# A change to a kernel

A Trainium2 kernel in raw Bass. Each change is traced through the code before it is run; then its result is given, and at the end why.

## The inputs

From the reference program:

~~~python
kernel_name = 'mk_adaln_d1_jaxref_r8_c17eb3'
~~~

The reference program's inputs, by name, type and shape:

~~~text
L0_attn_x: float32 [2, 512, 256]
L0_attn_Wq: float32 [256, 256]
L0_attn_Wk: float32 [256, 256]
L0_attn_Wv: float32 [256, 256]
L0_attn_Wo: float32 [256, 256]
L0_attn_conv_w: float32 [256, 1, 4]
L0_attn_conv_b: float32 [256]
L0_attn_Wig: float32 [256, 256]
L0_attn_big: float32 [256]
L0_attn_Wog: float32 [256, 256]
L0_attn_bog: float32 [256]
L0_attn_Wg: float32 [256, 16]
L0_attn_bg: float32 [16]
L0_attn_vnw: float32 [16]
L0_attn_vnb: float32 [16]
L0_attn_mnw: float32 [16]
L0_attn_mnb: float32 [16]
L0_attn_gnw: float32 [256]
L0_attn_gnb: float32 [256]
L0_attn_ln1w: float32 [256]
L0_attn_ln1b: float32 [256]
L0_attn_ln2w: float32 [256]
L0_attn_ln2b: float32 [256]
L0_attn_Wgate: float32 [256, 1024]
L0_attn_Wval: float32 [256, 1024]
L0_attn_Wout: float32 [1024, 256]
L0_ffn_gate_weight: float32 [16, 256]
L0_ffn_gate_up_weights: float32 [16, 352, 256]
L0_ffn_down_weights: float32 [16, 256, 176]
L0_ffn_shared_gate_up: float32 [704, 256]
L0_ffn_shared_down: float32 [256, 352]
L0_c: float32 [2, 256]
L0_wmod: float32 [256, 1536]
~~~

## The kernel

This version passes the check below. Parts that the changes do not touch are left out, as marked.

~~~python
import concourse.bass as bass
from concourse import mybir
from contextlib import ExitStack
FP32 = mybir.dt.float32
FP32R = mybir.dt.float32r
ALU = mybir.AluOpType
ACT = mybir.ActivationFunctionType
AX = mybir.AxisListType
P = 128
NB = 2
T = 512
C = 256
KC = C // P
NT = T // P
NH, HD = 16, 16
KCONV = 4
PAD = KCONV - 1
FF = 1024
NF = FF // P
NE, FE = 16, 176
NG = NE + 1
HIDDEN = NE * FE + 2 * FE
NM = -(-HIDDEN // P)
WM = 2 * KC * P + C
TOPK = 4
EPS = 1e-5
LN_HALF = -0.6931471805599453
COLS = ["ln1w", "ln1b", "cw0", "cw1", "cw2", "cw3", "cb", "big", "bg", "bog", "gnw", "gnb", "ln2w", "ln2b"]
ONCE = ["vnw", "vnb", "mnw", "mnb"]
NPAR = 2 * len(COLS) + len(ONCE)
MATS = ["q", "k", "ig", "v", "ga", "og", "o"]
LOG_SET, SILU_SET = "natural_log_exp_and_others", "silu_and_others"
LEAD = 8
NQ = NM + LEAD
SLOTS = 4
NCH_FF, NCH_OUT = 4, 2
NR = NE * FE // P
GATES = 3
ORDER = [NR, NR + 1, *range(6), NR + 2, *range(6, NR)]
def tile_of(q):
    return ORDER[q % NM]
def step_of(b, i):
    return i + LEAD * b
def gated_tile(b, i):
    return tile_of(step_of(b, i)) < NR
def gate_number(b, i):
    return sum(gated_tile(b, j) for j in range(i))
def gate_pieces(t):
    edges = sorted({t * P, (t + 1) * P, *(e * FE for e in range(NE + 1) if t * P < e * FE < (t + 1) * P)})
    return [(a // FE, a - t * P, b - t * P) for a, b in zip(edges, edges[1:])]
TENSOR_PLAN = """
    shift.0 shift.1 modulation.0 modulation.1 t1.0 q.0 t1.1 k.0 q.1 k.1 v.0 ig.0 ga.0 ssk.0 og.0 v.1 ssv.0 ig.1
    ga.1 u.0 ssk.1 mem.0 og.1 oc.0 vo.0 ssv.1 wo.0 tw.0 u.1 mem.1 oc.1 t2.0 vo.1 up.0.0 wo.1 up.0.1 tw.1
    down.0.0 up.0.2 down.0.1 up.0.3 down.0.2 up.0.4 down.0.3 t2.1 up.0.5 down.0.4 up.0.6 down.0.5 up.0.7
    down.0.6 down.0.7 up.1.0 tm.0 up.1.1 down.1.0 up.1.2 down.1.1 up.1.3 down.1.2 up.1.4 t3.0 down.1.3 up.1.5
    logits.0 down.1.4 up.1.6 down.1.5 up.1.7 wt.0 down.1.6 down.1.7 tm.1 eup.0.0 eup.0.1 edown.0.0 eup.0.2
    edown.0.1 eup.0.3 edown.0.2 t3.1 eup.0.4 edown.0.3 eup.0.5 logits.1 edown.0.4 eup.0.6 edown.0.5 wt.1 eup.0.7
    edown.0.6
"""
SCALAR_PLAN = """
    shift.0 shift.1 wsm.0 wsm.1 gate.0 wsm.2 chunk.0 chunk.1 gate.1 h1.0 q.0 h1.1 wsm.3 wsm.4 wsm.5 wsm.6 k.0
    xconv.0 v.0 q.1 k.1 ig.0 ga.0 xconv.1 og.0 rk.0 v.1 rv.0 ig.1 ga.1 sqm.0 rm.0 og.1 sqo.0 ro.0 rk.1 gated.0
    rv.1 wo.0 chunk.2 sqm.1 rm.1 chunk.3 sqo.1 chunk.4 h2.0 ro.1 gated.1 silu.0.0 chunk.5 wo.1 hid.0.0 silu.0.1
    hid.0.1 silu.0.2 hid.0.2 silu.0.3 hid.0.3 silu.0.4 hid.0.4 silu.0.5 hid.0.5 h2.1 silu.0.6 hid.0.6 silu.0.7
    hid.0.7 acc.0 silu.1.0 hid.1.0 silu.1.1 hid.1.1 silu.1.2 hid.1.2 silu.1.3 hid.1.3 silu.1.4 hid.1.4 h3.0
    silu.1.5 hid.1.5 exp.0 ehigh.0.0 silu.1.6 hid.1.6 silu.1.7 ehigh.0.1 hid.1.7 acc.1 ehigh.0.2 esilu.0.0
    ehid.0.0 ehigh.0.3 esilu.0.1 ehid.0.1 ehigh.0.4 esilu.0.2 ehid.0.2 ehigh.0.5 esilu.0.3 ehid.0.3 ehigh.0.6
    esilu.0.4 h3.1 ehid.0.4 ehigh.0.7 esilu.0.5 exp.1 ehid.0.5 ehigh.0.8 esilu.0.6 ehid.0.6 ehigh.0.9 esilu.0.7
    ehid.0.7
"""
VECTOR_PLAN = """
    var0.0 var0.1 scaled0.0 shifted.0 var1.0 scaled0.1 shifted.1 var1.1 hn1.0 vsum scaled modc hn1.1 h1lo.0
    modg.0 modg.1 h1lo.1 conv.0.0 conv.0.1 xlo.0 conv.1.0 conv.1.1 a1.0 xlo.1 gamma.0 uk.0 uv.0 mem.0 a1.1
    gamma.1 o1.0 osig.0 gated.0 uk.1 outlo.0 uv.1 wo.0 mem.1 var2.0 o1.1 osig.1 hn2.0 h2lo.0 gated.1 outlo.1
    prod.0.0 hidlo.0.0 prod.0.1 wo.1 var2.1 hidlo.0.1 prod.0.2 hidlo.0.2 prod.0.3 hidlo.0.3 hn2.1 prod.0.4
    hidlo.0.4 prod.0.5 hidlo.0.5 prod.0.6 hidlo.0.6 prod.0.7 hidlo.0.7 h2lo.1 prod.1.0 hidlo.1.0 sum3.0 gated3.0
    prod.1.1 plus_x.0 hidlo.1.1 var3.0 prod.1.2 hidlo.1.2 prod.1.3 hn3.0 hidlo.1.3 prod.1.4 hidlo.1.4 h3lo.0
    prod.1.5 lgsub.0 hidlo.1.5 topk.0 prod.1.6 hidlo.1.6 prod.1.7 hidlo.1.7 wt.0 sum3.1 gated3.1 egated.0.0
    plus_x.1 elo.0.0 var3.1 egated.0.1 elo.0.1 egated.0.2 elo.0.2 hn3.1 egated.0.3 elo.0.3 egated.0.4 h3lo.1
    elo.0.4 egated.0.5 lgsub.1 topk.1 elo.0.5 egated.0.6 elo.0.6 egated.0.7 elo.0.7 wt.1
"""
POOL_PLAN = """
    rstd.0.0 rstd.1.0 wsm.0 rstd.0.1 rstd.1.1 wsm.1 vcentre wsm.2 wsm.3 wsm.4 sqk.0 wsm.5 sqv.0 wsm.6 sqk.1
    chunk.0 chunk.1 sqq.0 sqq.1 sqv.1 chunk.2 rstd.0.2 chunk.3 chunk.4 chunk.5 rstd.1.2 rstd.0.3 elow.0 elow.1 elow.2 elow.3 rstd.1.3 elow.4 elow.5 elow.6 elow.7
"""
def plan(text):
    for step in text.split():
        name, *args = step.split(".")
        yield name, [int(a) for a in args]
def adaln_block_kernel(nc, x, cT, wmod, par, wsm, wff, wout, wgate, wmoe, sel, mats, out):
    ctx = ExitStack()
    with ctx:
        def sb(name, shape, dt=FP32):
            return ctx.enter_context(nc.sbuf_tensor(name, shape, dt))
        def sem(name):
            return ctx.enter_context(nc.semaphore(name))
        mats_sb = sb("mats_sb", [P, 3, P])
        ident, blk, cen = (mats_sb[:, i, :] for i in range(3))
        blk_eps = sb("blk_eps", [P, P])
        par_sb = sb("par_sb", [P, NPAR])
        half = sb("half", [P, NPAR])
        wg_sb = sb("wg_sb", [P, KC, NE])
        cT_sb = sb("cT_sb", [P, KC * NB])
        cs = sb("cs", [P, KC * NB])
        cB = sb("cB", [P, KC * NB, P])
        const = sb("const", [P, 6])
        mod = sb("mod", [P, NB, 4, C])
        modc = sb("modc", [P, 2 * KC, NB])
        gtmp = sb("gtmp", [P, 2, C])
        wsm_hi = sb("wsm_hi", [P, KC, len(MATS) * C], FP32R)
        wsm_lo = sb("wsm_lo", [P, KC, len(MATS) * C], FP32R)
        wff_hi = sb("wff_hi", [P, KC, 2 * FF], FP32R)
        wff_lo = sb("wff_lo", [P, KC, 2 * FF], FP32R)
        wout_hi = sb("wout_hi", [P, NF, C], FP32R)
        wout_lo = sb("wout_lo", [P, NF, C], FP32R)
        stage = sb("stage", [P, 2, 1024])
        wT = sb("wT", [NE, NB, T])
        w_rows = nc.dram_tensor("w_rows", (NB, NE, T), FP32)
        vmean = sb("vmean", [P, KC * NH])
        hm = [sb(f"hm{b}", [P, NT, C]) for b in range(NB)]
        hpad = [sb(f"hpad{b}", [P, KC, PAD + T]) for b in range(NB)]
        W = [[sb(f"w{b}_{i}", [P, KC, T]) for i in range(7)] for b in range(NB)]
        a_hi = [sb(f"a_hi{b}", [P, KC, T], FP32R) for b in range(NB)]
        a_lo = [sb(f"a_lo{b}", [P, KC, T], FP32R) for b in range(NB)]
        b_hi = [sb(f"b_hi{b}", [P, KC, T], FP32R) for b in range(NB)]
        b_lo = [sb(f"b_lo{b}", [P, KC, T], FP32R) for b in range(NB)]
        st = [sb(f"st{b}", [P, NT, 6]) for b in range(NB)]
        mv = [sb(f"mv{b}", [P, NT, 2]) for b in range(NB)]
        rr = [sb(f"rr{b}", [P, NT]) for b in range(NB)]
        top8 = [sb(f"top8{b}", [P, NT, 8]) for b in range(NB)]
        sc = [sb(f"sc{b}", [P, NT, NE + 4]) for b in range(NB)]
        rep = [sb(f"rep{b}", [P, NT, NE + 4]) for b in range(NB)]
        sums = [sb(f"sums{b}", [P, NT]) for b in range(NB)]
        wres = [sb(f"wres{b}", [P, NT, NE]) for b in range(NB)]
        gate_b = [sb(f"gate_b{b}", [P, GATES, T]) for b in range(NB)]
        PS = [ctx.enter_context(nc.psum_tensor(f"ps{i}", [P, 2, T], FP32)) for i in range(4)]
        PA = lambda b: PS[2 * b]
        PB = lambda b: PS[2 * b + 1]
        tok = lambda ps: ps[:, :, :].rearrange("p a (t c) -> p (a t) c", c=C)
        wmod_raw = [W[0][2 + i] for i in range(3)]
        wsm_raw = [W[1][3 + i] for i in range(4)]
        v_raw = wsm_raw[MATS.index("v") // 2][:, :, MATS.index("v") % 2 * C:(MATS.index("v") % 2 + 1) * C]
        def col(name, c=0, of=None):
            j = 2 * COLS.index(name) + c if name in COLS else 2 * len(COLS) + ONCE.index(name)
            return (par_sb if of is None else of)[:, j:j + 1]
        def mat(w, name, k, m):
            o = MATS.index(name) * C + m * P
            return w[:, k, o:o + P]
        f32 = lambda ap: ap.bitcast(FP32)
        S = {}
        def s(name):
            return S[name]
        for name in (
            "cT_in par_in mats_in wg_in x_again out_done "
            "cs_ready cB_ready const_ready par_half blk_eps_ready "
            "mod_shift mod_shift_sb mod_gate mod_gate_sb mod_chan modc_ready modg_ready "
            "wsm_hi_ready vsum_ready vcentred wsm_ready chunk_hi chunk_split "
            "var0 rstd0 var1 rstd1 hn_ready t1_psum h1_full h1_lo "
            "q_psum q_used sqq_ready sqk_ready sqv_ready k_psum k_used v_psum v_used conv_ready x_hi x_lo "
            "ig_psum ig_tanh ga_psum ga_tanh og_psum og_tanh a1_done gamma_ready "
            "ssk_psum rk_ready ssv_psum rv_ready u_ready uc_psum mem_ready "
            "sqm_ready ssm_psum rm_ready o1_ready oc_psum sqo_ready vo_psum ro_ready "
            "gated out_hi out_lo wo_psum wo_sb tw_psum tw_used var2 rstd2 hn2_ready t2_psum h2_full h2_lo "
            "g_psum v2_psum silu_done prod_done hid_hi hid_lo down_done acc_sb tm_psum tm_used "
            "var3 rstd3 hn3_ready t3_psum h3_full h3_lo lg_psum lg_sub exp_done wres_ready wt_psum wt_ready "
            "dve_order act_order pool_order moe_hi moe_ready msum_sb mt_psum y_ready"
# ... lines 167 to 178 left out
        CH = [("ff", i) for i in range(NCH_FF)] + [("out", i) for i in range(NCH_OUT)]
# ... lines 180 to 187 left out
        def raw_slot(j):
            return W[1][4 + j][:, :, :].rearrange("p a n -> p (a n)")[:, 0:WM]
        flat = {id(w): w[:, :, :].rearrange("p k n -> p (k n)") for w in (wsm_hi, wsm_lo)}
        def mw(w, j, o=0, n=WM):
            return flat[id(w)][:, j * WM + o:j * WM + o + n]
        def mgu(w, j, k, which):
            return mw(w, j, (2 * k + which) * P, P)
        def mdn(w, j, m):
            return mw(w, j, 2 * KC * P + m * P, P)
        block = ctx.enter_context(nc.Block())
        @block.sync
        def _(sp):
            def load_wsm(i):
                n = min(2 * C, len(MATS) * C - i * 2 * C)
                sp.dma_start(wsm_raw[i][:, :, 0:n], wsm[:, :, i * 2 * C:i * 2 * C + n]).then_inc(wsm_in[i], 16)
            def load_x(b, ready):
                sp.dma_start(tok(W[b][0]), x[b * T:(b + 1) * T, :].rearrange("(t p) c -> p t c", p=P)).then_inc(ready, 16)
            def load_wmod(i):
                sp.dma_start(wmod_raw[i][:, :, :], wmod[:, :, i * T:(i + 1) * T]).then_inc(wmod_in[i], 16)
# ... lines 207 to 211 left out
            load_x(1, x_in[1])
            load_wmod(1)
            load_wmod(2)
            load_wsm(0)
            load_wsm(1)
            load_wsm(2)
            load_wsm(3)
            sp.dma_start(wg_sb[:, :, :], wgate).then_inc(s("wg_in"), 16)
            for n, (kind, i) in enumerate(CH):
                if n >= 2:
                    sp.wait_ge(s("chunk_split"), n - 1)
                src = {"ff": lambda: wff[:, :, i * 512:(i + 1) * 512], "out": lambda: wout[:, 4 * i:4 * i + 4, :]}[kind]()
                sp.dma_start(chunk(n)[0], src).then_inc(stage_in[n % 2], 16)
            for b in range(NB):
                sp.wait_ge(s("gated"), KC * (b + 1))
                if b:
                    sp.wait_ge(s("x_again"), 16)
                load_x(b, s("x_again"))
            sp.wait_ge(s("vo_psum"), KC * NB)
            sp.wait_ge(s("o1_ready"), KC * NB)
            def load_gate(b, i):
                if not 0 <= i < NM or not gated_tile(b, i):
                    return
                n = gate_number(b, i)
                if n == 0:
                    sp.wait_ge(s("wt_ready"), b + 1)
                    sp.dma_start(w_rows[b, :, :], wT[:, b, :]).then_inc(w_rows_in[b], 16)
                    sp.wait_ge(w_rows_in[b], 16)
                if n >= GATES:
                    sp.wait_ge(s(f"mprod{b}"), n - GATES + 1)
                for e, lo, hi in gate_pieces(tile_of(step_of(b, i))):
                    sp.dma_start(gate_b[b][lo:hi, n % GATES, :],
                                 w_rows[b, e:e + 1, :].broadcast_to([hi - lo, T])).then_inc(gate_in[b][n % GATES], 16)
            for q in range(NQ):
                if q >= 2:
                    sp.wait_ge(s("moe_ready"), q - 1)
                sp.dma_start(raw_slot(q % 2), wmoe[tile_of(q), :, :]).then_inc(raw_in[q % 2], 16)
                load_gate(0, q - 1)
                load_gate(1, q - 1 - LEAD)
            load_gate(1, NM - 1)
            for b in range(NB):
                sp.wait_ge(s("y_ready"), b + 1)
                sp.dma_start(out[b * T:(b + 1) * T, :].rearrange("(t p) c -> p t c", p=P),
                             hm[b][:, :, :]).then_inc(s("out_done"), 16)
            sp.wait_ge(s("out_done"), 16 * NB)
        @block.gpsimd
        def _(pool):
            n = [0]
            def link(ins):
                ins.then_inc(s("pool_order"), 1)
                n[0] += 1
                pool.wait_ge(s("pool_order"), n[0])
            def low(lo, raw, hi):
                return nc.gpsimd.tensor_tensor(lo, raw, f32(hi), ALU.subtract)
            for i, v in enumerate((EPS, 1e-12, EPS * 1e-12, LN_HALF, 1.0, -0.5)):
                nc.gpsimd.memset(const[:, i:i + 1], v)
            for b in range(NB):
                for i in range(4):
                    nc.gpsimd.memset(sc[b][:, :, NE + i:NE + i + 1], -5.0 - i)
                last = nc.gpsimd.memset(hpad[b][:, :, 0:PAD], 0.0)
            last.then_inc(s("const_ready"), 1)
            def wsm_low(m):
                raw = wsm_raw[m // 2][:, :, (m % 2) * C:(m % 2 + 1) * C]
                pool.wait_ge(s("wsm_hi_ready"), m + 1)
                low(wsm_lo[:, :, m * C:(m + 1) * C], raw, wsm_hi[:, :, m * C:(m + 1) * C]).then_inc(s("wsm_ready"), 1)
            def centre_v():
                pool.wait_ge(s("vsum_ready"), 1)
                g = v_raw.rearrange("p k (h d) -> p k h d", d=HD)
                vm = vmean[:, :].rearrange("p (k h) -> p k h", k=KC)
                for k in range(KC):
                    last = nc.gpsimd.tensor_tensor(g[:, k], g[:, k],
                                                   vm[:, k].unsqueeze(2).broadcast_to([P, NH, HD]), ALU.subtract)
                last.then_inc(s("vcentred"), 1)
            def square(b, dst, src, given, ready):
                if b == 0:
                    pool.wait_ge(s("mod_chan"), 1)
                    pool.wait_ge(s("mod_gate"), NB)
                else:
                    pool.wait_ge(s("wsm_ready"), len(MATS))
                for c in range(KC):
                    pool.wait_ge(s(given), KC * b + c + 1)
                    nc.gpsimd.tensor_tensor(W[b][dst][:, c, :], W[b][src][:, c, :], W[b][src][:, c, :],
                                            ALU.mult).then_inc(s(ready), 1)
            def chunk_low(c):
                raw, hi, lo = chunk(c)
                pool.wait_ge(s("chunk_hi"), c + 1)
                low(lo, raw, hi).then_inc(s("chunk_split"), 1)
            def rstd(b, i):
                pool.wait_ge(s(f"var{i}"), b + 1)
                link(nc.gpsimd.tensor_scalar(rr[b][:, :], mv[b][:, :, 1], EPS, None, ALU.add))
                nc.gpsimd.tensor_tensor(rr[b][:, :], rr[b][:, :], const[:, 5:6].broadcast_to([P, NT]),
                                        ALU.pow).then_inc(s(f"rstd{i}"), 1)
            def moe_low(q):
                pool.wait_ge(s("moe_hi"), q + 1)
                low(mw(wsm_lo, q % SLOTS), raw_slot(q % 2), mw(wsm_hi, q % SLOTS)).then_inc(s("moe_ready"), 1)
            steps = {
                "sqq": lambda b: square(b, 4, 1, "q_used", "sqq_ready"),
                "sqk": lambda b: square(b, 5, 2, "k_used", "sqk_ready"),
                "sqv": lambda b: square(b, 6, 3, "v_used", "sqv_ready"),
                "wsm": wsm_low, "vcentre": centre_v, "chunk": chunk_low, "rstd": rstd, "elow": moe_low,
            }
            for name, args in plan(POOL_PLAN):
                steps[name](*args)
            for q in range(LEAD, NQ):
                moe_low(q)
        @block.scalar
        def _(act):
            n = [0]
            loaded = [None]
            def link(ins):
                ins.then_inc(s("act_order"), 1)
                n[0] += 1
                act.wait_ge(s("act_order"), n[0])
            def table(name):
                if loaded[0] != name:
                    nc.scalar.preload_act_table_set(name)
                    loaded[0] = name
            eps, tiny, epstiny, lnhalf, one = (const[:, i:i + 1] for i in range(5))
            def rsqrt(out, in_, bias, scale=1.0, bias2=0.0):
                table(LOG_SET)
                link(nc.scalar.activation(out, in_, ACT.Ln, bias=bias, scale=scale))
                return nc.scalar.activation(out, out, ACT.Exp, scale=-0.5, bias=bias2)
            table(SILU_SET)
            act.wait_ge(s("cT_in"), 16)
            nc.scalar.activation(cs[:, :], cT_sb[:, :], ACT.Silu).then_inc(s("cs_ready"), 1)
            act.wait_ge(s("const_ready"), 1)
            def to_high_and_full(b, hi, full, ps, scale, bias, ready):
                for c in range(KC):
                    nc.scalar.activation(full(c), ps[:, c, :], ACT.Identity, scale=scale(c), bias=bias(c))
                    nc.scalar.activation(hi[:, c, :], ps[:, c, :], ACT.Identity, scale=scale(c),
                                         bias=bias(c)).then_inc(s(ready), 1)
            def wsm_high(m):
# ... lines 344 to 347 left out
                nc.scalar.activation(wsm_hi[:, :, m * C:(m + 1) * C],
                                     wsm_raw[m // 2][:, :, (m % 2) * C:(m % 2 + 1) * C],
                                     ACT.Copy).then_inc(s("wsm_hi_ready"), 1)
            def shift(b):
                act.wait_ge(s("mod_shift"), b + 1)
                nc.scalar.activation(mod[:, b, 1, :], PA(b)[:, 0, C:2 * C], ACT.Identity, bias=one)
                nc.scalar.activation(mod[:, b, 0, :], PA(b)[:, 0, 0:C], ACT.Copy).then_inc(s("mod_shift_sb"), 1)
            def h1(b):
                act.wait_ge(s("par_in"), 16)
                act.wait_ge(s("t1_psum"), b + 1)
                to_high_and_full(b, a_hi[b], lambda c: hpad[b][:, c, PAD:PAD + T], PB(b),
                                 lambda c: col("ln1w", c), lambda c: col("ln1b", c), "h1_full")
            def gate(b):
                act.wait_ge(s("mod_gate"), b + 1)
                nc.scalar.activation(mod[:, b, 2:4, :], PA(b)[:, 1, :].rearrange("p (j c) -> p j c", c=C),
                                     ACT.Copy).then_inc(s("mod_gate_sb"), 1)
            def q(b):
                for m in range(KC):
                    act.wait_ge(s("q_psum"), KC * b + m + 1)
                    nc.scalar.activation(W[b][1][:, m, :], PA(b)[:, m, :], ACT.Copy).then_inc(s("q_used"), 1)
            def k(b):
                if b == 0:
                    act.wait_ge(s("mod_gate"), NB)
                for m in range(KC):
                    act.wait_ge(s("k_psum"), KC * b + m + 1)
                    nc.scalar.activation(W[b][2][:, m, :], PB(b)[:, m, :], ACT.Copy).then_inc(s("k_used"), 1)
            def xconv(b):
                table(SILU_SET)
                for c in range(KC):
                    act.wait_ge(s("conv_ready"), KC * b + c + 1)
                    link(nc.scalar.activation(W[b][0][:, c, :], W[b][0][:, c, :], ACT.Silu))
                    nc.scalar.activation(b_hi[b][:, c, :], W[b][0][:, c, :], ACT.Copy).then_inc(s("x_hi"), 1)
# ... lines 380 to 387 left out
            def tanh_half(b, dst, ps, bias, given, ready):
                table(SILU_SET)
                for c in range(KC):
                    act.wait_ge(s(given), KC * b + c + 1)
                    nc.scalar.activation(dst[:, c, :], ps[:, c, :], ACT.Tanh, scale=0.5,
                                         bias=col(bias, c, of=half)).then_inc(s(ready), 1)
            def ig(b):
                act.wait_ge(s("par_half"), 1)
                act.wait_ge(s("x_lo"), KC * (b + 1))
                tanh_half(b, W[b][0], PB(b), "big", "ig_psum", "ig_tanh")
            def ga(b):
                tanh_half(b, hpad[b][:, :, 0:T], PA(b), "bg", "ga_psum", "ga_tanh")
            def og(b):
                act.wait_ge(s("a1_done"), KC * (b + 1))
                tanh_half(b, W[b][0], PA(b), "bog", "og_psum", "og_tanh")
            def rk(b):
                table(LOG_SET)
                for c in range(KC):
                    act.wait_ge(s("ssk_psum"), KC * b + c + 1)
                    rsqrt(W[b][5][:, c, :], PB(b)[:, c, :], tiny, scale=float(HD),
                          bias2=lnhalf).then_inc(s("rk_ready"), 1)
            def rv(b):
                table(LOG_SET)
                for c in range(KC):
                    act.wait_ge(s("ssv_psum"), KC * b + c + 1)
                    rsqrt(W[b][6][:, c, :], PA(b)[:, c, :], eps).then_inc(s("rv_ready"), 1)
            def sqm(b):
                for c in range(KC):
                    act.wait_ge(s("mem_ready"), KC * b + c + 1)
                    nc.scalar.activation(W[b][5][:, c, :], W[b][3][:, c, :], ACT.Square).then_inc(s("sqm_ready"), 1)
            def rm(b):
                table(LOG_SET)
                for c in range(KC):
                    act.wait_ge(s("ssm_psum"), KC * b + c + 1)
                    rsqrt(W[b][5][:, c, :], PA(b)[:, c, :], eps).then_inc(s("rm_ready"), 1)
            def sqo(b):
                for c in range(KC):
                    act.wait_ge(s("oc_psum"), KC * b + c + 1)
                    nc.scalar.activation(W[b][6][:, c, :], PB(b)[:, c, :], ACT.Square).then_inc(s("sqo_ready"), 1)
            def ro(b):
                table(LOG_SET)
                for c in range(KC):
                    act.wait_ge(s("vo_psum"), KC * b + c + 1)
                    rsqrt(W[b][6][:, c, :], PA(b)[:, c, :], epstiny).then_inc(s("ro_ready"), 1)
            def gated(b):
                for c in range(KC):
                    act.wait_ge(s("gated"), KC * b + c + 1)
                    nc.scalar.activation(a_hi[b][:, c, :], W[b][2][:, c, :], ACT.Copy).then_inc(s("out_hi"), 1)
            def wo(b):
                for c in range(KC):
                    act.wait_ge(s("wo_psum"), KC * b + c + 1)
                    nc.scalar.activation(W[b][3][:, c, :], PA(b)[:, c, :], ACT.Copy).then_inc(s("wo_sb"), 1)
            def h2(b):
                act.wait_ge(s("t2_psum"), b + 1)
                to_high_and_full(b, b_hi[b], lambda c: W[b][3][:, c, :], PA(b),
                                 lambda c: col("ln2w", c), lambda c: col("ln2b", c), "h2_full")
            def silu(b, f):
                i = b * NF + f
                table(SILU_SET)
                act.wait_ge(s("g_psum"), i + 1)
                nc.scalar.activation(W[b][1][:, f % 2, :], PA(b)[:, 0, :], ACT.Silu).then_inc(s("silu_done"), 1)
# ... lines 449 to 454 left out
            def acc(b):
                act.wait_ge(s("h2_lo"), KC * (b + 1))
                act.wait_ge(s("down_done"), (b + 1) * NF)
                for c in range(KC):
                    nc.scalar.activation(W[b][3][:, c, :], PB(b)[:, c, :], ACT.Copy).then_inc(s("acc_sb"), 1)
            def h3(b):
                act.wait_ge(s("modc_ready"), 1)
                act.wait_ge(s("t3_psum"), b + 1)
                to_high_and_full(b, b_hi[b], lambda c: W[b][3][:, c, :], PB(b),
                                 lambda c: modc[:, KC + c, b:b + 1], lambda c: modc[:, c, b:b + 1], "h3_full")
            def exp(b):
                table(LOG_SET)
                act.wait_ge(s("lg_sub"), b + 1)
                nc.scalar.activation(rep[b][:, :, 0:NE], rep[b][:, :, 0:NE], ACT.Exp).then_inc(s("exp_done"), 1)
            def chunk_high(c):
                act.wait_ge(stage_in[c % 2], 16 * (c // 2 + 1))
                raw, hi, _ = chunk(c)
                nc.scalar.activation(hi, raw, ACT.Copy).then_inc(s("chunk_hi"), 1)
# ... lines 473 to 481 left out
            def moe_silu(b, i):
                table(SILU_SET)
                act.wait_ge(s(f"mg_psum{b}"), i + 1)
                nc.scalar.activation(W[b][1][:, i % 2, :], PS[2 * b + 1][:, 0, :], ACT.Silu).then_inc(s(f"msilu{b}"), 1)
            def moe_hid(b, i):
                act.wait_ge(s(f"mgated{b}"), i + 1)
                if i >= 2:
                    act.wait_ge(s(f"mdown{b}"), i - 1)
                nc.scalar.activation(a_hi[b][:, i % 2, :], W[b][3][:, i % 2, :], ACT.Copy).then_inc(s(f"mhi{b}"), 1)
            def moe(b, i):
                moe_silu(b, i)
                moe_hid(b, i)
            steps = {
                "wsm": wsm_high, "chunk": chunk_high, "shift": shift, "h1": h1, "gate": gate, "q": q, "k": k,
                "xconv": xconv, "v": v, "ig": ig, "ga": ga, "og": og, "rk": rk, "rv": rv, "sqm": sqm, "rm": rm,
                "sqo": sqo, "ro": ro, "gated": gated, "wo": wo, "h2": h2, "silu": silu, "hid": hid, "acc": acc,
                "h3": h3, "exp": exp, "ehigh": lambda b, q: moe_high(q), "esilu": moe_silu, "ehid": moe_hid,
# ... lines 499 to 501 left out
            def sum_out(b):
                act.wait_ge(s(f"mdown{b}"), NM)
                for c in range(KC):
                    nc.scalar.activation(W[b][0][:, c, :], PS[2 * b][:, c, :], ACT.Copy).then_inc(s("msum_sb"), 1)
# ... lines 506 to 515 left out
        def _(dve):
            n = [0]
            def done(ins):
                ins.then_inc(s("dve_order"), 1)
                n[0] += 1
                return n[0]
            def link(ins):
                dve.wait_ge(s("dve_order"), done(ins))
# ... lines 524 to 530 left out
            def normalise(b, dst, rows):
                for t in range(NT):
                    last = nc.vector.tensor_scalar(dst[:, t, :], rows[:, t, :], mv[b][:, t, 0:1], rr[b][:, t:t + 1],
                                                   ALU.subtract, ALU.mult)
                return last
            def per_token(b, i):
                return mod[:, b, i, :].unsqueeze(1).broadcast_to([P, NT, C])
            dve.wait_ge(s("const_ready"), 1)
            dve.wait_ge(s("cs_ready"), 1)
            nc.vector.tensor_copy(cB[:, :, :], cs[:, :].unsqueeze(2).broadcast_to([P, KC * NB, P])).then_inc(s("cB_ready"), 1)
            def minus_high(lo, full, hi, c, given, b, ready):
                dve.wait_ge(s(given), KC * b + c + 1)
                nc.vector.tensor_tensor(lo[:, c, :], full, f32(hi[:, c, :]), ALU.subtract).then_inc(s(ready), 1)
            def var0(b):
                dve.wait_ge(x_in[b], 16)
                stats(b, tok(W[b][0]), "var0")
# ... lines 547 to 561 left out
            def var1(b):
                dve.wait_ge(s("dve_order"), at["shifted", b])
                stats(b, hm[b], "var1")
            def hn1(b):
                dve.wait_ge(s("rstd1"), b + 1)
                normalise(b, tok(W[b][1]), hm[b]).then_inc(s("hn_ready"), 1)
            def vsum():
                dve.wait_ge(wsm_in[MATS.index("v") // 2], 16)
                vw = v_raw.rearrange("p k (h d) -> p k h d", d=HD)
                link(nc.vector.tensor_reduce(vmean[:, :].rearrange("p (k h) -> p k h", k=KC), vw, AX.X, ALU.add))
                nc.vector.tensor_scalar(vmean[:, :], vmean[:, :], 1.0 / HD, None, ALU.mult).then_inc(s("vsum_ready"), 1)
            def scaled():
                dve.wait_ge(s("par_in"), 16)
                nc.vector.tensor_scalar(half[:, :], par_sb[:, :], 0.5, None, ALU.mult).then_inc(s("par_half"), 1)
                dve.wait_ge(s("mats_in"), 16)
                nc.vector.tensor_scalar(blk_eps[:, :], blk, EPS * HD, None, ALU.mult).then_inc(s("blk_eps_ready"), 1)
# ... lines 578 to 583 left out
            def h1lo(b):
                for c in range(KC):
                    minus_high(a_lo[b], hpad[b][:, c, PAD:PAD + T], a_hi[b], c, "h1_full", b, "h1_lo")
# ... lines 587 to 597 left out
            def xlo(b):
                for c in range(KC):
                    minus_high(b_lo[b], W[b][0][:, c, :], b_hi[b], c, "x_hi", b, "x_lo")
# ... lines 601 to 606 left out
            def gamma(b):
                dve.wait_ge(s("ga_tanh"), KC * (b + 1))
                nc.vector.tensor_scalar(hpad[b][:, :, 0:T], hpad[b][:, :, 0:T], 0.5, 0.5,
                                        ALU.mult, ALU.add).then_inc(s("gamma_ready"), 1)
            def modg(b):
# ... lines 612 to 614 left out
                g = mod[:, b, 2:4, :]
                link(nc.vector.tensor_scalar(gtmp[:, :, :], g, 0.0, 2.0, ALU.is_ge, ALU.mult))
                link(nc.vector.tensor_scalar(gtmp[:, :, :], gtmp[:, :, :], -1.0, None, ALU.add))
                link(nc.vector.tensor_tensor(g, g, gtmp[:, :, :], ALU.mult))
                nc.vector.scalar_tensor_tensor(g, g, 0.25, gtmp[:, :, :], ALU.max, ALU.mult).then_inc(s("modg_ready"), 1)
            def uk(b):
                for c in range(KC):
                    dve.wait_ge(s("a1_done"), KC * b + c + 1)
                    dve.wait_ge(s("rk_ready"), KC * b + c + 1)
                    done(nc.vector.tensor_tensor(W[b][2][:, c, :], W[b][2][:, c, :], W[b][5][:, c, :], ALU.mult))
# ... lines 625 to 633 left out
            def mem(b):
                dve.wait_ge(s("gamma_ready"), b + 1)
                for c in range(KC):
                    dve.wait_ge(s("uc_psum"), KC * b + c + 1)
                    nc.vector.tensor_tensor_scan(W[b][3][:, c, :], hpad[b][:, c, 0:T], PB(b)[:, c, :], 0.0,
                                                 ALU.mult, ALU.add).then_inc(s("mem_ready"), 1)
            def o1(b):
# ... lines 641 to 648 left out
            def osig(b):
                dve.wait_ge(s("og_tanh"), KC * (b + 1))
                done(nc.vector.tensor_scalar(W[b][0][:, :, :], W[b][0][:, :, :], 0.5, 0.5, ALU.mult, ALU.add))
            def gated(b):
                at = [0] * KC
                for c in range(KC):
                    dve.wait_ge(s("ro_ready"), KC * b + c + 1)
                    at[c] = done(nc.vector.scalar_tensor_tensor(W[b][2][:, c, :], PB(b)[:, c, :], col("gnw", c),
                                                                W[b][6][:, c, :], ALU.mult, ALU.mult))
                    dve.wait_ge(s("dve_order"), at[c])
                    nc.vector.scalar_tensor_tensor(W[b][2][:, c, :], W[b][2][:, c, :], col("gnb", c),
                                                   W[b][0][:, c, :], ALU.add, ALU.mult).then_inc(s("gated"), 1)
            def outlo(b):
                for c in range(KC):
                    minus_high(a_lo[b], W[b][2][:, c, :], a_hi[b], c, "out_hi", b, "out_lo")
            def wo(b):
                dve.wait_ge(s("tw_psum"), b + 1)
                nc.vector.tensor_tensor(hm[b][:, :, :], hm[b][:, :, :], tok(PB(b)), ALU.add).then_inc(s("tw_used"), 1)
            def var2(b):
                dve.wait_ge(s("tw_used"), b + 1)
                stats(b, hm[b], "var2")
            def hn2(b):
                dve.wait_ge(s("rstd2"), b + 1)
                normalise(b, tok(W[b][1]), hm[b]).then_inc(s("hn2_ready"), 1)
            def h2lo(b):
                for c in range(KC):
                    minus_high(b_lo[b], W[b][3][:, c, :], b_hi[b], c, "h2_full", b, "h2_lo")
# ... lines 676 to 681 left out
            def hidlo(b, f):
                i = b * NF + f
                dve.wait_ge(s("hid_hi"), i + 1)
                nc.vector.tensor_tensor(a_lo[b][:, f % 2, :], W[b][2][:, f % 2, :], f32(a_hi[b][:, f % 2, :]),
                                        ALU.subtract).then_inc(s("hid_lo"), 1)
            def sum3(b):
                dve.wait_ge(s("tm_psum"), b + 1)
                nc.vector.tensor_tensor(hm[b][:, :, :], hm[b][:, :, :], tok(PA(b)), ALU.add).then_inc(s("tm_used"), 1)
            def gated3(b):
                dve.wait_ge(s("tm_used"), b + 1)
                dve.wait_ge(s("modg_ready"), b + 1)
                at["gated3", b] = done(nc.vector.tensor_tensor(hm[b][:, :, :], hm[b][:, :, :], per_token(b, 2),
                                                               ALU.mult))
            def plus_x(b):
                dve.wait_ge(s("x_again"), 16 * (b + 1))
                dve.wait_ge(s("dve_order"), at["gated3", b])
                at["x", b] = done(nc.vector.tensor_tensor(hm[b][:, :, :], hm[b][:, :, :], tok(W[b][0]), ALU.add))
            def var3(b):
                dve.wait_ge(s("dve_order"), at["x", b])
                stats(b, hm[b], "var3")
            def hn3(b):
                dve.wait_ge(s("rstd3"), b + 1)
                normalise(b, tok(W[b][1]), hm[b]).then_inc(s("hn3_ready"), 1)
            def h3lo(b):
                for c in range(KC):
                    minus_high(b_lo[b], W[b][3][:, c, :], b_hi[b], c, "h3_full", b, "h3_lo")
# ... lines 708 to 730 left out
            def weights_out(b):
                dve.wait_ge(s("wt_psum"), b + 1)
                nc.vector.tensor_copy(wT[:, b, :], PB(b)[0:NE, 0, :]).then_inc(s("wt_ready"), 1)
            def moe_gated(b, i):
                j, up_bank = i % 2, PS[2 * b + 1][:, 1, :]
# ... lines 736 to 748 left out
            def moe_lo(b, i):
                j = i % 2
                dve.wait_ge(s(f"mhi{b}"), i + 1)
                nc.vector.tensor_tensor(a_lo[b][:, j, :], W[b][3][:, j, :], f32(a_hi[b][:, j, :]),
                                        ALU.subtract).then_inc(s(f"mlo{b}"), 1)
            def moe(b, i):
                moe_gated(b, i)
                moe_lo(b, i)
# ... lines 757 to 765 left out
            def finish(b):
                dve.wait_ge(s("mt_psum"), b + 1)
                link(nc.vector.tensor_tensor(tok(W[b][2]), tok(PS[2 * b + 1]), per_token(b, 3), ALU.mult))
                nc.vector.tensor_tensor(hm[b][:, :, :], hm[b][:, :, :], tok(W[b][2]), ALU.add).then_inc(s("y_ready"), 1)
            for q in range(LEAD, NQ):
                if q < NM:
                    moe(0, q)
                moe(1, q - LEAD)
                if q == NM + 1:
                    finish(0)
            finish(1)
        @block.tensor
        def _(pe):
            mm = nc.tensor.matmul
            def product(out, w_hi, w_lo, r_hi, r_lo, hi_in, lo_in, ready, start=True, stop=True, by_k=False):
                kk = range(len(r_hi))
                def high(m, k):
                    mm(out(m), w_hi(k, m), r_hi[k], start=start and k == 0, stop=False)
                    mm(out(m), w_lo(k, m), r_hi[k], start=False, stop=False)
                if by_k:
                    for k in kk:
                        hi_in(k)
                        for m in range(KC):
                            high(m, k)
                for m in range(KC):
                    if not by_k:
                        for k in kk:
                            if m == 0:
                                hi_in(k)
                            high(m, k)
                    for k in kk:
                        if m == 0:
                            lo_in(k)
                        last = mm(out(m), w_hi(k, m), r_lo[k], start=False, stop=stop and k == kk[-1])
                    if ready:
                        last.then_inc(s(ready), 1)
                return last
            def small(name, b, out, hi, lo, hi_ready, lo_ready, ready, by_k=False):
                pe.wait_ge(s("wsm_ready"), MATS.index(name) + 1)
                product(lambda m: out[:, m, :], lambda k, m: mat(wsm_hi, name, k, m),
                        lambda k, m: mat(wsm_lo, name, k, m),
                        [hi[:, k, :] for k in range(KC)], [lo[:, k, :] for k in range(KC)],
                        lambda k: pe.wait_ge(s(hi_ready), KC * b + k + 1),
                        lambda k: pe.wait_ge(s(lo_ready), KC * b + k + 1), ready, by_k=by_k)
            def to_channels(out, rows):
                for c in range(KC):
                    for t in range(NT):
                        last = nc.tensor.transpose(out[:, c, t * P:(t + 1) * P], rows[:, t, c * P:(c + 1) * P], ident)
                return last
            def to_tokens(out, chans, given):
                for c in range(KC):
                    given(c)
                    for t in range(NT):
                        last = nc.tensor.transpose(out[:, t, c * P:(c + 1) * P], chans[:, c, t * P:(t + 1) * P], ident)
                return last
            cB4 = cB[:, :, :].rearrange("p (k b) m -> p k b m", b=NB)
            def shift(b):
                pe.wait_ge(s("cB_ready"), 1)
                pe.wait_ge(wmod_in[0], 16)
                for k in range(KC):
                    last = mm(PA(b)[:, 0, :], cB4[:, k, b, :], wmod_raw[0][:, k, :], start=k == 0, stop=k == KC - 1)
                last.then_inc(s("mod_shift"), 1)
            def t1(b):
                pe.wait_ge(s("mats_in"), 16)
                pe.wait_ge(s("hn_ready"), b + 1)
                to_channels(PB(b), tok(W[b][1])).then_inc(s("t1_psum"), 1)
            def modulation(b):
                pe.wait_ge(wmod_in[1], 16)
                pe.wait_ge(wmod_in[2], 16)
                if b == 0:
                    pe.wait_ge(s("mod_shift_sb"), 1)
                    for j in range(2 * KC):
                        part = wmod_raw[1][:, :, C + j * P:C + (j + 1) * P] if j < KC else \
                            wmod_raw[2][:, :, (j - KC) * P:(j - KC + 1) * P]
                        for k in range(KC):
                            last = mm(PA(0)[:, 0, j * NB:(j + 1) * NB], part[:, k, :], cs[:, k * NB:(k + 1) * NB],
                                      start=k == 0, stop=k == KC - 1)
                    last.then_inc(s("mod_chan"), 1)
                for g, part in enumerate((wmod_raw[1][:, :, 0:C], wmod_raw[2][:, :, C:2 * C])):
                    for k in range(KC):
                        last = mm(PA(b)[:, 1, g * C:(g + 1) * C], cB4[:, k, b, :], part[:, k, :],
                                  start=k == 0, stop=k == KC - 1)
                last.then_inc(s("mod_gate"), 1)
            def q(b):
                pe.wait_ge(s("mod_gate_sb"), b + 1)
                pe.wait_ge(s("modc_ready"), 1)
                small("q", b, PA(b), a_hi[b], a_lo[b], "h1_full", "h1_lo", "q_psum", by_k=True)
            def k(b):
                small("k", b, PB(b), a_hi[b], a_lo[b], "h1_full", "h1_lo", "k_psum")
            def v(b):
                pe.wait_ge(s("q_used"), KC * (b + 1))
                small("v", b, PA(b), a_hi[b], a_lo[b], "h1_full", "h1_lo", "v_psum")
            def ig(b):
                pe.wait_ge(s("k_used"), KC * (b + 1))
                small("ig", b, PB(b), b_hi[b], b_lo[b], "x_hi", "x_lo", "ig_psum", by_k=True)
            def ga(b):
                pe.wait_ge(s("v_used"), KC * (b + 1))
                small("ga", b, PA(b), b_hi[b], b_lo[b], "x_hi", "x_lo", "ga_psum")
            def ssk(b):
                for c in range(KC):
                    pe.wait_ge(s("ig_tanh"), KC * b + c + 1)
                    pe.wait_ge(s("sqk_ready"), KC * b + c + 1)
                    mm(PB(b)[:, c, :], blk, W[b][5][:, c, :], start=True, stop=True).then_inc(s("ssk_psum"), 1)
            def og(b):
                pe.wait_ge(s("ga_tanh"), KC * (b + 1))
                small("og", b, PA(b), b_hi[b], b_lo[b], "x_hi", "x_lo", "og_psum")
            def ssv(b):
                for c in range(KC):
                    pe.wait_ge(s("og_tanh"), KC * b + c + 1)
                    pe.wait_ge(s("sqv_ready"), KC * b + c + 1)
                    mm(PA(b)[:, c, :], blk, W[b][6][:, c, :], start=True, stop=True).then_inc(s("ssv_psum"), 1)
            def u(b):
                for c in range(KC):
                    pe.wait_ge(s("rk_ready"), KC * b + c + 1)
                    pe.wait_ge(s("u_ready"), KC * b + c + 1)
                    mm(PB(b)[:, c, :], cen, W[b][3][:, c, :], start=True, stop=True).then_inc(s("uc_psum"), 1)
            def mem(b):
                for c in range(KC):
                    pe.wait_ge(s("rv_ready"), KC * b + c + 1)
                    pe.wait_ge(s("sqm_ready"), KC * b + c + 1)
                    mm(PA(b)[:, c, :], blk, W[b][5][:, c, :], start=True, stop=True).then_inc(s("ssm_psum"), 1)
            def oc(b):
                for c in range(KC):
                    pe.wait_ge(s("mem_ready"), KC * b + c + 1)
                    pe.wait_ge(s("o1_ready"), KC * b + c + 1)
                    mm(PB(b)[:, c, :], cen, W[b][3][:, c, :], start=True, stop=True).then_inc(s("oc_psum"), 1)
            def vo(b):
                pe.wait_ge(s("blk_eps_ready"), 1)
                for c in range(KC):
                    pe.wait_ge(s("sqq_ready"), KC * b + c + 1)
                    pe.wait_ge(s("rm_ready"), KC * b + c + 1)
                    mm(PA(b)[:, c, :], blk_eps[:, :], W[b][4][:, c, :], start=True, stop=False)
                    pe.wait_ge(s("sqo_ready"), KC * b + c + 1)
                    mm(PA(b)[:, c, :], blk, W[b][6][:, c, :], start=False, stop=True).then_inc(s("vo_psum"), 1)
            def wo(b):
                pe.wait_ge(s("ro_ready"), KC * (b + 1))
                small("o", b, PA(b), a_hi[b], a_lo[b], "out_hi", "out_lo", "wo_psum", by_k=True)
            def tw(b):
                pe.wait_ge(s("gated"), KC * (b + 1))
                to_tokens(tok(PB(b)), W[b][3],
                          lambda c: pe.wait_ge(s("wo_sb"), KC * b + c + 1)).then_inc(s("tw_psum"), 1)
            def t2(b):
                pe.wait_ge(s("hn2_ready"), b + 1)
                to_channels(PA(b), tok(W[b][1])).then_inc(s("t2_psum"), 1)
            def ff_down(b, f):
                i = b * NF + f
                pe.wait_ge(s("chunk_split"), NCH_FF + 1 + f // 4)
                product(lambda m: PB(b)[:, m, :], lambda k, m: wout_hi[:, f, m * P:(m + 1) * P],
                        lambda k, m: wout_lo[:, f, m * P:(m + 1) * P],
                        [a_hi[b][:, f % 2, :]], [a_lo[b][:, f % 2, :]],
                        lambda k: pe.wait_ge(s("hid_hi"), i + 1), lambda k: pe.wait_ge(s("hid_lo"), i + 1),
                        None, start=f == 0, stop=f == NF - 1, by_k=True).then_inc(s("down_done"), 1)
            def half_ff(b, f, which, ready):
                o = (2 * f + which) * P
                out = PA(b)[:, which, :]
                for k in range(KC):
                    mm(out, wff_hi[:, k, o:o + P], b_hi[b][:, k, :], start=k == 0, stop=False)
                    mm(out, wff_lo[:, k, o:o + P], b_hi[b][:, k, :], start=False, stop=False)
                if f == 0 and which == 0:
                    pe.wait_ge(s("h2_lo"), KC * (b + 1))
                for k in range(KC):
                    last = mm(out, wff_hi[:, k, o:o + P], b_lo[b][:, k, :], start=False, stop=k == KC - 1)
                last.then_inc(s(ready), 1)
            def ff_up(b, f):
# ... lines 930 to 935 left out
                    pe.wait_ge(s("silu_done"), i)
                half_ff(b, f, 0, "g_psum")
                if f:
                    pe.wait_ge(s("prod_done"), i)
                half_ff(b, f, 1, "v2_psum")
            def tm(b):
                to_tokens(tok(PA(b)), W[b][3],
                          lambda c: pe.wait_ge(s("acc_sb"), KC * b + c + 1)).then_inc(s("tm_psum"), 1)
            def t3(b):
                pe.wait_ge(s("hn3_ready"), b + 1)
                to_channels(PB(b), tok(W[b][1])).then_inc(s("t3_psum"), 1)
            def logits(b):
                pe.wait_ge(s("wg_in"), 16)
                pe.wait_ge(s("h3_full"), KC * (b + 1))
                pe.wait_ge(s("tm_used"), b + 1)
                for t in range(NT):
                    for k in range(KC):
                        last = mm(tok(PA(b))[:, t, 0:NE], W[b][3][:, k, t * P:(t + 1) * P], wg_sb[:, k, :],
                                  start=k == 0, stop=k == KC - 1)
                last.then_inc(s("lg_psum"), 1)
            def weights_out(b):
                pe.wait_ge(s("wres_ready"), b + 1)
                for t in range(NT):
                    last = nc.tensor.transpose(PB(b)[0:NE, 0, t * P:(t + 1) * P], wres[b][:, t, :], ident)
                last.then_inc(s("wt_psum"), 1)
            def moe_half(b, slot, which):
                bank = PS[2 * b + 1][:, which, :]
                for k in range(KC):
                    mm(bank, mgu(wsm_hi, slot, k, which), b_hi[b][:, k, :], start=k == 0, stop=False)
                    mm(bank, mgu(wsm_lo, slot, k, which), b_hi[b][:, k, :], start=False, stop=False)
                    last = mm(bank, mgu(wsm_hi, slot, k, which), b_lo[b][:, k, :], start=False, stop=k == KC - 1)
                return last
            def moe_up(b, i):
                q = step_of(b, i)
                if i == 0:
                    pe.wait_ge(s("h3_lo"), KC * (b + 1))
                    pe.wait_ge(s("wt_ready"), b + 1)
                    pe.wait_ge(s("chunk_split"), len(CH))
                pe.wait_ge(s("moe_ready"), q + 1)
                if i:
                    pe.wait_ge(s(f"msilu{b}"), i)
                moe_half(b, q % SLOTS, 0).then_inc(s(f"mg_psum{b}"), 1)
                if i:
                    pe.wait_ge(s(f"mgated{b}"), i)
                moe_half(b, q % SLOTS, 1).then_inc(s(f"mu_psum{b}"), 1)
            def moe_down(b, i):
                slot, j = step_of(b, i) % SLOTS, i % 2
                pe.wait_ge(s(f"mhi{b}"), i + 1)
                for m in range(KC):
                    mm(PS[2 * b][:, m, :], mdn(wsm_hi, slot, m), a_hi[b][:, j, :], start=i == 0, stop=False)
                    mm(PS[2 * b][:, m, :], mdn(wsm_lo, slot, m), a_hi[b][:, j, :], start=False, stop=False)
                pe.wait_ge(s(f"mlo{b}"), i + 1)
                for m in range(KC):
                    last = mm(PS[2 * b][:, m, :], mdn(wsm_hi, slot, m), a_lo[b][:, j, :], start=False, stop=i == NM - 1)
                last.then_inc(s(f"mdown{b}"), 1)
            steps = {
                "shift": shift, "t1": t1, "modulation": modulation, "q": q, "k": k, "v": v, "ig": ig, "ga": ga,
                "ssk": ssk, "og": og, "ssv": ssv, "u": u, "mem": mem, "oc": oc, "vo": vo, "wo": wo, "tw": tw, "t2": t2,
                "up": ff_up, "down": ff_down, "tm": tm, "t3": t3, "logits": logits, "wt": weights_out,
                "eup": moe_up, "edown": moe_down,
            }
            for name, args in plan(TENSOR_PLAN):
                steps[name](*args)
            moe_up(0, LEAD)
            moe_down(0, LEAD - 1)
            moe_up(1, 0)
            for q in range(LEAD + 1, NM):
                moe_down(0, q - 1)
                moe_up(0, q)
                moe_down(1, q - 1 - LEAD)
                moe_up(1, q - LEAD)
            moe_down(0, NM - 1)
            for q in range(NM, NQ):
                moe_up(1, q - LEAD)
                moe_down(1, q - 1 - LEAD)
                if q == NM + 1:
                    to_tokens(tok(PS[1]), W[0][0], lambda c: pe.wait_ge(s("msum_sb"), c + 1)).then_inc(s("mt_psum"), 1)
            moe_down(1, NM - 1)
            to_tokens(tok(PS[3]), W[1][0], lambda c: pe.wait_ge(s("msum_sb"), KC + c + 1)).then_inc(s("mt_psum"), 1)
def kernel(**inputs):
    import numpy as np
    import concourse.bacc as bacc
    from concourse.bass_utils import run_bass_kernel_spmd
    a = {k.replace("L0_", ""): np.asarray(v) for k, v in inputs.items()}
    f = np.float32
    def rows(w):
        return np.ascontiguousarray(w.reshape(-1, P, w.shape[1]).transpose(1, 0, 2))
    per_channel = {
        "ln1w": a["attn_ln1w"], "ln1b": a["attn_ln1b"], "cb": a["attn_conv_b"], "big": a["attn_big"],
        "bg": np.repeat(a["attn_bg"], HD), "bog": a["attn_bog"], "gnw": a["attn_gnw"], "gnb": a["attn_gnb"],
        "ln2w": a["attn_ln2w"], "ln2b": a["attn_ln2b"],
        **{f"cw{k}": a["attn_conv_w"][:, 0, k] for k in range(KCONV)},
    }
    par = np.concatenate([per_channel[n].reshape(KC, P).T for n in COLS]
                         + [np.tile(a["attn_" + n], P // HD)[:, None] for n in ONCE], axis=1)
    wsm = rows(np.concatenate([a["attn_Wq"], a["attn_Wk"], a["attn_Wig"], a["attn_Wv"],
                               np.repeat(a["attn_Wg"], HD, axis=1), a["attn_Wog"], a["attn_Wo"]], axis=1))
    gv = np.stack([a["attn_Wgate"].reshape(C, NF, P), a["attn_Wval"].reshape(C, NF, P)], axis=2)
    wff = rows(gv.reshape(C, 2 * FF))
    wout = rows(a["attn_Wout"])
    gu, sg = a["ffn_gate_up_weights"], a["ffn_shared_gate_up"]
    fill = NM * P - HIDDEN
    gate = np.concatenate([gu[:, :FE].reshape(-1, C), sg[:2 * FE], np.zeros((fill, C), f)])
    up = np.concatenate([gu[:, FE:].reshape(-1, C), sg[2 * FE:], np.zeros((fill, C), f)])
    down = np.concatenate([a["ffn_down_weights"].transpose(0, 2, 1).reshape(-1, C), a["ffn_shared_down"].T,
                           np.zeros((fill, C), f)])
    g = np.stack([gate, up]).reshape(2, NM, P, KC, P).transpose(1, 4, 3, 0, 2).reshape(NM, P, 2 * KC * P)
    wmoe = np.concatenate([g, down.reshape(NM, P, C)], axis=2)
    unit = np.minimum(np.arange(NM * P) // FE, NE)
    sel = np.tile((unit[None, :] == np.arange(NG)[:, None]).astype(f), (3, 1))
    head = np.arange(P) // HD
    block_mean = ((head[:, None] == head[None, :]) / HD).astype(f)
    mats = np.stack([np.eye(P, dtype=f), block_mean, np.eye(P, dtype=f) - block_mean], axis=1)
# ... lines 1049 to 1056 left out
    args = [nc.dram_tensor(k, v.shape, FP32, kind="ExternalInput").ap() for k, v in arrays.items()]
    args.append(nc.dram_tensor("out", (NB * T, C), FP32, kind="ExternalOutput").ap())
# ... lines 1059 to 1062 left out
~~~

## The check

Each version is built for the chip and then run in the instruction-level simulator with its race detector on. The run must end, and the outputs must be finite and agree with the reference within bounds. A version can fail by a data race, a semaphore race, a deadlock, NaN or inf, wrong values, a read of memory that it has not written, or a refusal by the build. The simulator fills memory that was never written with NaN and refuses most reads of bytes that still belong to an earlier tile.

## Change 1, to the kernel above

~~~diff
--- before.py
+++ after.py
@@ -49,7 +49,7 @@
     edges = sorted({t * P, (t + 1) * P, *(e * FE for e in range(NE + 1) if t * P < e * FE < (t + 1) * P)})
     return [(a // FE, a - t * P, b - t * P) for a, b in zip(edges, edges[1:])]
 TENSOR_PLAN = """
-    shift.0 shift.1 modulation.0 modulation.1 t1.0 q.0 t1.1 k.0 q.1 k.1 v.0 ig.0 ga.0 ssk.0 og.0 v.1 ssv.0 ig.1
+    warm.3 shift.0 shift.1 modulation.0 modulation.1 warm.5 t1.0 warm.1 q.0 t1.1 k.0 q.1 k.1 v.0 ig.0 ga.0 ssk.0 og.0 v.1 ssv.0 ig.1
     ga.1 u.0 ssk.1 mem.0 og.1 oc.0 vo.0 ssv.1 wo.0 tw.0 u.1 mem.1 oc.1 t2.0 vo.1 up.0.0 wo.1 up.0.1 tw.1
     down.0.0 up.0.2 down.0.1 up.0.3 down.0.2 up.0.4 down.0.3 t2.1 up.0.5 down.0.4 up.0.6 down.0.5 up.0.7
     down.0.6 down.0.7 up.1.0 tm.0 up.1.1 down.1.0 up.1.2 down.1.1 up.1.3 down.1.2 up.1.4 t3.0 down.1.3 up.1.5
@@ -107,6 +107,7 @@
         mod = sb("mod", [P, NB, 4, C])
         modc = sb("modc", [P, 2 * KC, NB])
         gtmp = sb("gtmp", [P, 2, C])
+        zero = gtmp[:, :, :].rearrange("p a c -> p (a c)")
         wsm_hi = sb("wsm_hi", [P, KC, len(MATS) * C], FP32R)
         wsm_lo = sb("wsm_lo", [P, KC, len(MATS) * C], FP32R)
         wff_hi = sb("wff_hi", [P, KC, 2 * FF], FP32R)
@@ -265,6 +266,7 @@
                 return nc.gpsimd.tensor_tensor(lo, raw, f32(hi), ALU.subtract)
             for i, v in enumerate((EPS, 1e-12, EPS * 1e-12, LN_HALF, 1.0, -0.5)):
                 nc.gpsimd.memset(const[:, i:i + 1], v)
+            nc.gpsimd.memset(gtmp[:, :, :], 0.0)
             for b in range(NB):
                 for i in range(4):
                     nc.gpsimd.memset(sc[b][:, :, NE + i:NE + i + 1], -5.0 - i)
@@ -819,6 +821,10 @@
                         last = nc.tensor.transpose(out[:, t, c * P:(c + 1) * P], chans[:, c, t * P:(t + 1) * P], ident)
                 return last
             cB4 = cB[:, :, :].rearrange("p (k b) m -> p k b m", b=NB)
+            def warm(n):
+                pe.wait_ge(s("const_ready"), 1)
+                for i in range(n):
+                    mm(PB(1)[:, 0, :], zero[:, 0:P], zero[:, :], start=True, stop=True)
             def shift(b):
                 pe.wait_ge(s("cB_ready"), 1)
                 pe.wait_ge(wmod_in[0], 16)
@@ -989,7 +995,7 @@
                     last = mm(PS[2 * b][:, m, :], mdn(wsm_hi, slot, m), a_lo[b][:, j, :], start=False, stop=i == NM - 1)
                 last.then_inc(s(f"mdown{b}"), 1)
             steps = {
-                "shift": shift, "t1": t1, "modulation": modulation, "q": q, "k": k, "v": v, "ig": ig, "ga": ga,
+                "warm": warm, "shift": shift, "t1": t1, "modulation": modulation, "q": q, "k": k, "v": v, "ig": ig, "ga": ga,
                 "ssk": ssk, "og": og, "ssv": ssv, "u": u, "mem": mem, "oc": oc, "vo": vo, "wo": wo, "tw": tw, "t2": t2,
                 "up": ff_up, "down": ff_down, "tm": tm, "t3": t3, "logits": logits, "wt": weights_out,
                 "eup": moe_up, "edown": moe_down,
~~~

### Trace

**Step 1. Hunks in order.**
- `TENSOR_PLAN`: `warm.3` goes before `shift.0`, `warm.5` between `modulation.1` and `t1.0`, `warm.1` between `t1.0` and `q.0`.
- `zero`: a [128, 512] FP32 view of `gtmp` [P, 2, C]; no new bytes.
- Pool: `memset(gtmp[:, :, :], 0.0)` after the `const` memsets, before the `sc` and `hpad` memsets.
- `warm(n)`: waits `const_ready` ≥ 1, then n matmuls into `PB(1)[:, 0, :]`, that is PS[3] bank 0, reading `gtmp`.
- `steps` of the tensor engine gains the key `warm`.

**Step 2. Are operands and parsing legal?** `plan` splits `warm.3` into the name and `[3]`, so `warm(3)` is called. The stationary operand is `zero[:, 0:P]`, [128, 128]; the moving one is [128, 512]; the output is 512 fp32, 2048 bytes, one bank. Both operands are FP32 in SBUF, the same kind as `blk` against `W[b][5][:, c, :]` in `ssk`. The shapes and memories fit the Trainium skill's page on PSUM, which limits a matmul to one bank.

**Step 3. Are the zeros there before the first read?** The memset precedes `last.then_inc(s("const_ready"), 1)` on Pool. Each Q7 core serves its own 16 partitions of every instruction in turn, and the increment needs all eight cores, so `const_ready` = 1 covers the `gtmp` memset. `warm` waits on 1. The DVE also has `dve.wait_ge(s("const_ready"), 1)` ahead of all its plan steps, so Pool's write is ordered ahead of the DVE's writes to `gtmp`. This closes.

**Step 4. Can the new wait hang?** Pool's memsets come before any Pool wait, so `const_ready` reaches 1 unconditionally. It has one increment and is never cleared. No cycle arises, and no second increment can meet the wait.

**Step 5. Does PS[3] bank 0 clash?** `shift.0`, `shift.1` and `modulation` write PA(0) and PA(1), that is PS[0] and PS[2]. `t1.0` writes PB(0) = PS[1]. The first other user of PS[3] is `t1.1`, after the last `warm` on the same queue. ACT's `h1(1)` reads PB(1) only after `t1_psum` ≥ 2. The Trainium skill's TensorE page says matmuls start and complete in program order, so all nine warm writes precede that read. `t1.1` overwrites all 512 columns of the bank. This closes.

**Step 6. Who overwrites `gtmp` while PE may still read it?** On the DVE, `modg(b)` has `link(nc.vector.tensor_scalar(gtmp[:, :, :], g, 0.0, 2.0, ALU.is_ge, ALU.mult))`. The question is whether each warm read is ordered ahead of `modg.0`.
- `VECTOR_PLAN` runs `hn1.1 h1lo.0 modg.0`. `h1lo.0` waits `h1_full` ≥ 1, then ≥ 2.
- ACT's `h1(0)` makes those two increments, after `act.wait_ge(s("t1_psum"), 1)`.
- `t1_psum` reaches 1 on the last transpose of `t1.0`.
- `warm.3` and `warm.5` (eight matmuls) lie before `t1.0` on PE. In-order completion puts their reads before that increment, hence before `modg.0`.

**Step 7. And `warm.1`?** It is issued after `t1.0`, so `t1_psum` = 1 says nothing of it. It carries no `then_inc`. The next PE increments after it are in `q.0` (`q_psum` 1, 2) and `t1.1` (`t1_psum` 2). `q.0` itself waits `h1_full` and `h1_lo`, which ACT and DVE produce ahead of `modg.0`. For order, the DVE would need to wait on `q_psum`, on `t1_psum` ≥ 2, or on something derived from them before `modg.0`.

The printed chain offers none. ACT's plan has `gate.1 h1.0 q.0`, so `q_used` follows `h1.0`'s increments. `h1lo.0` needs only `h1_full`. `modg` also needs the gate data, which ACT's `gate(0)` supplies after `mod_gate` ≥ 1, an increment from before `warm.5`. Three lines at the head of `modg` are left out, so an extra wait there cannot be read. The printed producers for its inputs need nothing later than `modulation`.

**Step 8. Does timing or value rescue it?** `warm.1` probably finishes long before `h1.0` and `h1lo.0`, but that is duration, not an edge. If it read +1 or −1 values, the bank would be overwritten by `t1.1`, so outputs would stay right. The fault is purely an unordered write after read: PE reading `gtmp`, DVE writing it.

**Step 9. `modg.1`.** It comes next on the DVE and writes `gtmp` again before `h1lo.1`, the first printed wait that leads to `t1.1`. It adds no order either.

**Step 10. Forecast.** Build, deadlock, PSUM and initialisation all close. The remaining fault is the read of `gtmp` by `warm.1` against the first write of `modg.0`, which no printed semaphore orders. A race detector should report it; the unseen head of `modg` and favourable timing are the remaining doubts.

Verdict before the run: it fails with a data race (chance of passing: 15 in 100).

### Result

The version failed with a data race.

~~~text
RaceCondition: Single-core race (core 0)
WRITE(gtmp) without proper synchronization with prior op READ(gtmp) which is PE instruction #37, but this WRITE is only synchronized with PE instructions through #36.
Prior Instruction I-2079 :  PE Matmult wait:S[const_ready]>=1 out=[dt.float32@ps3_set:[[1024, 128], [1, 512]]] in=[dt.float32@gtmp_set:[[512, 128], [1, 512]], dt.float32@gtmp_set:[[512, 128], [1, 128]]] start_tensor_calc=True stop_tensor_calc=True tile_size=(128, 128) tile_position=(0, 0) 
Current Instruction I-1249 : DVE TensorScalarPtr wait:S[mod_gate_sb]>=1 out=[dt.float32@gtmp_set:[[512, 128], [1, 512]]] in=[dt.float32@mod_set+512:[[2048, 128], [1, 512]], 0, 2] op0=AluOpType.is_ge reverse0=False op1=AluOpType.mult reverse1=False apply_transpose=False is_tensor_scalar_addr=False is_scalar_tensor_tensor=False is_tensor_tensor_scan=False negate_second_output=False  update:S[dve_order]++1
~~~

## Trying a fix

Step 7 found it. PE instruction #37 is the matmul of `warm.1`; 3+4+12+4+5+8 = 36 precede it. I-1249 is `modg.0`'s first write. The repair must signal the warm reads' completion; a semaphore awaited in `modg` keeps `warm.1` in place and allocates no SBUF.

~~~diff
--- before.py
+++ after.py
@@ -153,5 +153,5 @@
             return S[name]
         for name in (
-            "cT_in par_in mats_in wg_in x_again out_done "
+            "cT_in par_in mats_in wg_in x_again out_done warm_done "
             "cs_ready cB_ready const_ready par_half blk_eps_ready "
             "mod_shift mod_shift_sb mod_gate mod_gate_sb mod_chan modc_ready modg_ready "
@@ -615,4 +615,5 @@
                     dve.wait_ge(s("modg_ready"), b)
                 dve.wait_ge(s("mod_gate_sb"), b + 1)
+                dve.wait_ge(s("warm_done"), 3)
                 g = mod[:, b, 2:4, :]
                 link(nc.vector.tensor_scalar(gtmp[:, :, :], g, 0.0, 2.0, ALU.is_ge, ALU.mult))
@@ -825,5 +826,6 @@
                 pe.wait_ge(s("const_ready"), 1)
                 for i in range(n):
-                    mm(PB(1)[:, 0, :], zero[:, 0:P], zero[:, :], start=True, stop=True)
+                    last = mm(PB(1)[:, 0, :], zero[:, 0:P], zero[:, :], start=True, stop=True)
+                last.then_inc(s("warm_done"), 1)
             def shift(b):
                 pe.wait_ge(s("cB_ready"), 1)
~~~

Three `warm` calls give exactly three ordered increments, so a count of 3 covers all nine reads before any write of `modg`. `warm.1` needs only `const_ready` and the PE steps before it, whose DVE inputs precede `modg.0` in `VECTOR_PLAN`, so no cycle arises. One more semaphore is needed, likely available. The bank is still overwritten by `t1.1` on the same queue. Left-out lines leave a small doubt. Chance of passing: 93 in 100.

The patched version passed the check.

The pass confirms that the fault is cured and that the added semaphore fits; the patched version was not run on a chip. The cause's "must signal" is too strong: zeros in a tensor of their own would also remove this race, if 2048 more bytes a partition fit, which was not tried. All nine warm matmuls stay. The patch gives up the overlap of `modg.0` with `warm.1`; for `modg.1` the wait repeats what DVE queue order already gives.

## Why change 1 failed

The rule comes from the code's semaphores: a write on another engine needs a wait reached from an increment at or after the last read. Before the change, the printed accesses to `gtmp` were all on the DVE, inside `modg`, where `link` orders each write ahead of the next read. The view `zero` brought in reads on the PE, and that internal order does not reach them.

On a chip the race would be harmless to the output by the code: the warm result in `PB(1)[:, 0, :]` is overwritten across all 512 columns by `t1.1` before `h1(1)` reads it, and `modg` never depends on that read. Not run.

The trace in hindsight. Steps 6 and 7 decided it, and both hold: `t1_psum` = 1 covers `warm.3` and `warm.5`, but not the single matmul of `warm.1`.

Step 7 rested partly on the left-out head of `modg`. The message settles that door: the detector found no order after `warm.1` at the first `gtmp` write. Step 9's second writer, `modg.1`, is not named by the message; in the patched version it follows the same wait on `warm_done`, so that pair is ordered too.

To carry over. When filler matmuls borrow a buffer that another engine later writes, check for each of them that some increment on it, or on a later matmul, transpose or drain on its own queue, reaches that writer. A filler placed just past the last increment on that path is unordered, even when its neighbours are covered.
